# A change to a kernel

A Trainium2 kernel in raw Bass. Each change is traced through the code before it is run; then its result is given, and at the end why.

## The inputs

From the reference program:

~~~python
kernel_name = 'mk_adaln_d1_jaxref_r8_32c2e7'
~~~

The reference program's inputs, by name, type and shape:

~~~text
L0_attn_hidden_states: float32 [2, 1024, 256]
L0_attn_c_attn_w: float32 [256, 768]
L0_attn_c_attn_b: float32 [768]
L0_attn_c_proj_w: float32 [256, 256]
L0_attn_c_proj_b: float32 [256]
L0_attn_cam_gate: float32 [128]
L0_attn_cam_w0: float32 [1]
L0_attn_cam_w1: float32 [1]
L0_ffn_proj1: float32 [1024, 256]
L0_ffn_proj1_bias: float32 [1024]
L0_ffn_proj2: float32 [256, 1024]
L0_ffn_proj2_bias: float32 [256]
L0_ffn_gate_w: float32 [256, 8]
L0_c: float32 [2, 256]
L0_wmod: float32 [256, 1536]
~~~

## The kernel

This version passes the check below. Parts that the changes do not touch are left out, as marked.

~~~python
import concourse.bass as bass
from concourse import mybir
from contextlib import ExitStack
F32 = mybir.dt.float32
F32R = mybir.dt.float32r
ACT = mybir.ActivationFunctionType
ALU = mybir.AluOpType
AX = mybir.AxisListType
P = 128
B, S, E, H = 2, 1024, 256, 1024
DK = 128
EC, HC = E // P, H // P
T = S // P
HALF = 512
TH = HALF // P
QSCALE = 0.25
EPS = 1e-5
DEPTH = 0.5
NV = DK + E
UNITS = 2 * T
C_CT, C_BQ, C_BK, C_BVC, C_BV, C_GATE, C_B1, C_W0, C_W1 = 0, 4, 6, 8, 9, 11, 12, 20, 21
NCOLS = 22
def adaln_block_kernel(nc, x, cols, wmod, w_attn, wv_t, wp, rows, w1_t, w2_t, out):
# ... lines 24 to 27 left out
    with ctx:
        def sb(name, shape, dt=F32, scope=ctx):
            return scope.enter_context(nc.sbuf_tensor(name, shape, dt))
        def sem(name):
            return ctx.enter_context(nc.semaphore(name))
        x_all = sb("x_all", [P, B * T, E])
        ident = sb("ident", [P, P])
        cols_sb = sb("cols_sb", [P, NCOLS])
        exps = sb("exps", [P, EC * B + 1])
        sct = sb("sct", [P, EC, B])
# ... lines 38 to 43 left out
        modc = sb("modc", [P, B, 8])
# ... lines 45 to 54 left out
        xn = sb("xn", [P, TH, E])
        h32 = sb("h32", [P, 2, HALF])
# ... lines 57 to 70 left out
        ht_hi, ht_lo = (sb(f"ht_{n}", [P, EC, S], F32R) for n in ("hi", "lo"))
# ... lines 72 to 84 left out
        s_ps = [ctx.enter_context(nc.psum_tensor(f"s_ps{i}", [P, 2 * HALF], F32)) for i in range(2)]
        t_ps = [ctx.enter_context(nc.psum_tensor(f"t_ps{i}", [P, HALF], F32)) for i in range(2)]
        a_ps = [ctx.enter_context(nc.psum_tensor(f"a_ps{i}", [P, HALF], F32)) for i in range(2)]
        def s_bank(k):
            return s_ps[k // 2][:, (k % 2) * HALF:(k % 2 + 1) * HALF]
        def f(ap):
            return ap.bitcast(F32)
        cols_in, wmod1_in, wmod2_in, wqk_in, wv_in, wvt_in, wp_in, rows_in, w1_in, w2_in = (
            sem(n) for n in ("cols_in", "wmod1_in", "wmod2_in", "wqk_in", "wv_in", "wvt_in", "wp_in", "rows_in",
                             "w1_in", "w2_in"))
        x_in = [sem(f"x_in{i}") for i in range(TH + 2)]
        warm_ready, wv_raw_hi, wv_raw_lo = (sem(n) for n in ("warm_ready", "wv_raw_hi", "wv_raw_lo"))
        bst_first, mv_first, ve_first, rstd_first, xn_first = (
            sem(n) for n in ("bst_first", "mv_first", "ve_first", "rstd_first", "xn_first"))
        const_ready, ident_ready, bias_ready, lw_ready, exps_ready, plus1_ready, recip_ready, sct_ready, silu_ready, \
            mod1_psum, mod2_psum, mod_copied, mod_ready, gate_psum, gate_copied, gates_spread, gate_abs, gate_sign, gate_floor, \
            wvp_psum, row_psum, row_added, const_other, consts_ready, wqk_hi_ready, wqk_lo_ready, \
            wv_hi_ready, wv_lo_ready, wffn_hi, wffn_lo = (
                sem(n) for n in ("const_ready", "ident_ready", "bias_ready", "lw_ready", "exps_ready", "plus1_ready",
                                 "recip_ready", "sct_ready", "silu_ready", "mod1_psum", "mod2_psum", "mod_copied",
                                 "mod_ready", "gate_psum", "gate_copied", "gates_spread", "gate_abs", "gate_sign", "gate_floor",
                                 "wvp_psum", "row_psum", "row_added", "const_other", "consts_ready",
                                 "wqk_hi_ready", "wqk_lo_ready", "wv_hi_ready", "wv_lo_ready", "wffn_hi", "wffn_lo"))
        per = {}
        def lsem(name, n):
            s = sem(name)
            per[s] = n
            return s
        bst_ready, mv_ready, ve_ready, rstd_ready = (
            [lsem(f"{name}{norm}_ready", 2) for norm in (1, 2)] for name in ("bst", "mv", "ve", "rstd"))
        xn_ready = lsem("xn_ready", 4)
        ht_psum = lsem("ht_psum", 8)
        h32_ready = lsem("h32_ready", 8)
        hhi_ready = lsem("hhi_ready", 8)
        hlo_ready = lsem("hlo_ready", 8)
        qk_psum = lsem("qk_psum", 8)
        qk32_ready = lsem("qk32_ready", 8)
# ... lines 122 to 133 left out
        ptlo_ready = lsem("ptlo_ready", 2 * UNITS)
# ... lines 135 to 152 left out
        def wait(eng, s, it, k):
            assert 1 <= k <= per[s]
            eng.wait_ge(s, it * per[s] + k)
        def mm3(o, st_hi, st_lo, mv_hi, mv_lo, first=True, last=True):
            nc.tensor.matmul(o, st_hi, mv_hi, start=first, stop=False)
            nc.tensor.matmul(o, st_hi, mv_lo, start=False, stop=False)
            return nc.tensor.matmul(o, st_lo, mv_hi, start=False, stop=last)
        def fillers(b, s):
            prep = {0: [("gate", 0)], 1: [("mod", 1)], 2: [("row", 0)]} if b == 0 else {}
            work = {0: [("v", 3)] if b else [], 1: [("v", 4)], 2: [("v", 5)], 3: [("v", 6), ("qk", 4)], 4: [("v", 7), ("qk", 5)],
                    5: [("qk", 6)], 6: [("qk", 7)]}
            late = {5 + 2 * p: [("ctx", p)] for p in range(T // 2)}
            return work.get(s, []) + prep.get(s, []) + late.get(s, [])
        A_JOBS = [(0, "wvp", 0)]
# ... lines 167 to 171 left out
        A_READ_OUT = {"v": vlo_ready, "qk": qk32_ready, "ctx": tanh_ready, "pv": o1_ready, "f2": t2_ready,
                      "wvp": wv_lo_ready, "gate": gate_copied, "row": row_added}
        T_JOBS = []
        for b in range(B):
            T_JOBS += [(b, "h", r) for r in range(4)]
            if b == 0:
                T_JOBS += [(0, "mod", 1)]
            T_JOBS += [(b, "p", n) for n in range(2 * UNITS)] + [(b, "h", r) for r in range(4, 8)]
        T_READ_OUT = {"h": h32_ready, "p": ptlo_ready, "mod": mod_copied}
        def a_bank(b, kind, k):
            return a_ps[A_JOBS.index((b, kind, k)) % 2]
        def t_bank(b, kind, k):
            return t_ps[T_JOBS.index((b, kind, k)) % 2]
        def read_out(jobs, signals, job):
            n = jobs.index(job)
            if n < 2:
                return None
            b, kind, k = jobs[n - 2]
            if (b, kind) == (0, "h") and k < 4:
                return hlo_ready, k // 2 * 2 + 2
            s = signals[kind]
            return s, b * per.get(s, 0) + k + 1
        def gelu_of(n):
            return prob[:, (n % 6) // 2, (n % 2) * HALF:(n % 2 + 1) * HALF]
        def own_half(b):
            return slice(b * P // B, (b + 1) * P // B)
        def other_half(b):
            return own_half(B - 1 - b)
        def add_result(eng, e, b, t):
            wait(eng, t2_ready, b, t + 1)
            wait(eng, x2c_ready, b, t + 1)
            xt = x_all[:, b * T + t, :]
            e.tensor_tensor(xt, xt, o1[:, t % 2, :], ALU.add).then_inc(y_ready, 1)
        QK_JOBS = [(0, 0), (2, 0), (2, 1), (0, 1), (1, 0), (3, 0), (1, 1), (3, 1)]
        block = ctx.enter_context(nc.Block())
        @block.sync
        def _(sp):
            def load_x(i, t, n):
                sp.dma_start(x_all[:, t:t + n, :], x_v[:, t:t + n, :]).then_inc(x_in[i], 16)
# ... lines 211 to 214 left out
            load_x(1, 2, 2)
            sp.dma_start(wmod1_raw[:, :, :], wm[:, :, 0:2 * E]).then_inc(wmod1_in, 16)
            sp.dma_start(wattn_raw[:, :, 0:2 * E], wa[:, :, 0:2 * E]).then_inc(wqk_in, 16)
            sp.dma_start(wvt_raw[:, :, :], wv_t.rearrange("(c p) n -> p c n", p=P)).then_inc(wvt_in, 16)
# ... lines 219 to 242 left out
        def _(pool):
            G = nc.gpsimd
# ... lines 245 to 260 left out
            def inv_std_pair(h, g):
                n = slice(h * TH + 2 * g, h * TH + 2 * g + 2)
                pool.wait_ge(ve_ready[0] if g else ve_first, h + 1)
                G.tensor_tensor(rstd[:, n], ve[:, n], minus_half[:, 0:2], ALU.pow)\
                    .then_inc(rstd_ready[0] if g else rstd_first, 1)
            def wqk_low(i):
                pool.wait_ge(wqk_hi_ready, i + 1)
                for k in range(EC):
                    src, hi, lo = (a[:, k, :].rearrange("p (v m n) -> p v m n", m=EC, n=P)[:, :, i, :]
                                   for a in (wattn_raw[:, :, 0:2 * E], wqk_hi, wqk_lo))
                    last = G.tensor_tensor(lo, src, f(hi), ALU.subtract)
                last.then_inc(wqk_lo_ready, 1)
            def inv_std(b, n):
                h = slice((n % 2) * TH, (n % 2 + 1) * TH)
                wait(pool, ve_ready[n // 2], b, n % 2 + 1)
                G.tensor_tensor(rstd[:, h], ve[:, h], minus_half[:, :], ALU.pow).then_inc(rstd_ready[n // 2], 1)
            def divide_by_sum(b, u):
                wait(pool, rinv_ready, b, u + 1)
                G.tensor_scalar(prob[:, u % 3, :], prob[:, u % 3, :], rinv[:, u:u + 1], 1.0,
                                ALU.mult, ALU.mult).then_inc(pnorm_ready, 1)
            def split_ffn(n):
                src, hi, lo, arrived = (w1_raw, w1_hi, w1_lo, w1_in) if n < 4 else (w2_raw, w2_hi, w2_lo, w2_in)
                src, hi, lo = (a[:, :, :].rearrange("p c n -> p (c n)")[:, (n % 4) * HALF:(n % 4 + 1) * HALF]
                               for a in (src, hi, lo))
                pool.wait_ge(arrived, 16)
                G.tensor_scalar(hi, src, 1.0, 1.0, ALU.mult, ALU.mult).then_inc(wffn_hi, 1)
                pool.wait_ge(wffn_hi, n + 1)
                G.tensor_tensor(lo, src, f(hi), ALU.subtract).then_inc(wffn_lo, 1)
            def attn_const(b, t):
                pool.wait_ge(consts_ready, 1)
                wait(pool, xn_ready, b, 1 + t // TH)
                xt = x_all[:, b * T + t, :]
                G.tensor_tensor(xt, xt, consts[:, b, 0, :], ALU.add).then_inc(xc_ready, 1)
            def attn_residual(b, t):
                wait(pool, o1_ready, b, t + 1)
                wait(pool, xc_ready, b, t + 1)
                xt = x_all[:, b * T + t, :]
                G.tensor_tensor(xt, xt, o1[:, t % 2, :], ALU.add).then_inc(x2_ready, 1)
            def ffn_const(b, t):
                wait(pool, xn_ready, b, 3 + t // TH)
                xt = x_all[:, b * T + t, :]
                G.tensor_tensor(xt, xt, consts[:, b, 1, :], ALU.add).then_inc(x2c_ready, 1)
            def floor_gates():
                pool.wait_ge(gate_copied, 1)
                G.tensor_scalar(gate_sgn, gate_own, 0.0, -0.5, ALU.is_ge, ALU.add).then_inc(gate_sign, 1)
                pool.wait_ge(gate_sign, 1)
                G.tensor_tensor(gate_own, gate_own, gate_sgn, ALU.mult).then_inc(gate_abs, 1)
                pool.wait_ge(gate_abs, 1)
                G.tensor_scalar(gate_own, gate_own, 4.0, 0.5, ALU.mult, ALU.max).then_inc(gate_floor, 1)
                pool.wait_ge(gate_floor, 1)
                G.tensor_tensor(gate_own, gate_own, gate_sgn, ALU.mult).then_inc(gate_floor, 1)
            def finish_consts():
                pool.wait_ge(row_added, 1)
                pool.wait_ge(gates_spread, 16 * 2 * B)
                G.tensor_tensor(consts[:, 1, :, :], consts[:, 0, :, :], gates[:, 1, :, :], ALU.mult).then_inc(const_other, 1)
                pool.wait_ge(const_other, 1)
                G.tensor_tensor(consts[:, 0, :, :], consts[:, 0, :, :], gates[:, 0, :, :], ALU.mult).then_inc(consts_ready, 1)
# ... lines 318 to 369 left out
        def _(act):
            A = nc.scalar.activation
            act.wait_ge(cols_in, 16)
            A(exps[:, 0:EC * B], cols_sb[:, C_CT:C_CT + EC * B], ACT.Exp, scale=-1.0).then_inc(exps_ready, 1)
            act.wait_ge(lw_ready, 1)
            A(exps[:, EC * B:EC * B + 1], lw_arg[:, :], ACT.Exp, scale=-1.0).then_inc(exps_ready, 1)
            def wqk_high(i):
                for k in range(EC):
                    src, hi = (a[:, k, :].rearrange("p (v m n) -> p v m n", m=EC, n=P)[:, :, i, :]
                               for a in (wattn_raw[:, :, 0:2 * E], wqk_hi))
                    last = A(hi, src, ACT.Copy)
                last.then_inc(wqk_hi_ready, 1)
            def affine(b, r):
                wait(act, ht_psum, b, r + 1)
                if r >= 2 or b:
                    act.wait_ge(hlo_ready, b * 8 + r - 1)
                act.wait_ge(mod_ready, 1 + r // 4)
                v = 4 * (r // 4) + r % 2
                A(h32[:, r % 2, :], t_bank(b, "h", r)[:, :], ACT.Identity,
                  scale=modc[:, b, v + 2:v + 3], bias=modc[:, b, v:v + 1]).then_inc(h32_ready, 1)
            def h_high(r):
                if r % 2:
                    wait(act, ht_psum, 0, r + 1)
                    act.wait_ge(mod_ready, 1)
                else:
                    wait(act, h32_ready, 0, r + 1)
                c, n = r % 2, slice(r // 2 * HALF, (r // 2 + 1) * HALF)
                A(ht_hi[:, c, n], t_bank(0, "h", r)[:, :], ACT.Identity,
                  scale=modc[:, 0, c + 2:c + 3], bias=modc[:, 0, c:c + 1]).then_inc(hhi_ready, 1)
            def qk_bias(b, j):
                m, h = QK_JOBS[j]
                wait(act, qk_psum, b, j + 1)
                if j >= 3:
                    wait(act, qklo_ready, b, j - 2)
                src = s_bank(j) if j < 4 else a_bank(b, "qk", j)[:, :]
                if m < 2:
                    a = A(f32s[:, j % 3, :], src, ACT.Identity, scale=QSCALE, bias=bq_scaled[:, m:m + 1])
                else:
                    a = A(f32s[:, j % 3, :], src, ACT.Identity, bias=cols_sb[:, C_BK + m - 2:C_BK + m - 1])
                a.then_inc(qk32_ready, 1)
            def qk_high(j):
                m, h = QK_JOBS[j]
                scale, bias = (QSCALE, bq_scaled[:, m:m + 1]) if m < 2 else (1.0, cols_sb[:, C_BK + m - 2:C_BK + m - 1])
                A((q_hi if m < 2 else k_hi)[:, m % 2, h * HALF:(h + 1) * HALF], s_bank(j), ACT.Identity,
                  scale=scale, bias=bias).then_inc(qkhi_ready, 1)
            def v_high(b, t):
                wait(act, v_psum, b, t + 1)
                A(v_hi[:, t, :], a_bank(b, "v", t)[:, 0:NV], ACT.Copy).then_inc(vhi_ready, 1)
            def prob_high(b, u):
                for g in range(2):
                    wait(act, t_psum, b, 2 * u + g + 1)
                    if b == 0 and u == 0:
                        act.wait_ge(wv_lo_ready, 1)
                        act.wait_ge(wqk_lo_ready, 2)
                    A(pt_hi[:, (u // 2) % 2, 4 * g:4 * g + 4, (u % 2) * P:(u % 2 + 1) * P],
                      t_bank(b, "p", 2 * u + g)[:, :].rearrange("p (t n) -> p t n", n=P),
                      ACT.Copy).then_inc(pthi_ready, 1)
            def softmax_exp(b, u):
                wait(act, nmax_ready, b, u + 1)
                if b and u < 3:
                    wait(act, glo_ready, b - 1, 2 * HC)
                if u >= 3:
                    wait(act, t_psum, b, 2 * (u - 2))
                A(prob[:, u % 3, :], s_ps[u % 2][:, :], ACT.Exp, bias=nmax[:, u:u + 1],
                  accum_out=rsum[:, u:u + 1]).then_inc(exp_ready, 1)
            def cam_tanh(b, p):
                wait(act, ctx_psum, b, p + 1)
                if p >= 2:
                    wait(act, qplo_ready, b, p - 1)
                A(th[:, p % 2, :], a_bank(b, "ctx", p)[:, 0:2 * P], ACT.Tanh,
                  scale=cols_sb[:, C_GATE:C_GATE + 1], bias=gate_bias[:, :]).then_inc(tanh_ready, 1)
            def copy_gates():
                act.wait_ge(gate_psum, 1)
                A(gate_own[:, :], a_bank(0, "gate", 0)[:, :], ACT.Copy).then_inc(gate_copied, 1)
            def gelu(b, n):
                wait(act, f1_psum, b, n + 1)
                if n >= 6:
                    wait(act, glo_ready, b, n - 5)
                A(gelu_of(n), s_bank(n % 4), ACT.Gelu,
                  bias=cols_sb[:, C_B1 + n % HC:C_B1 + n % HC + 1]).then_inc(gelu_ready, 1)
                wait(act, gelu_ready, b, n + 1)
                A(gt_hi[:, n % HC, :], gelu_of(n), ACT.Copy).then_inc(ghi_ready, 1)
            act.wait_ge(wqk_in, 16)
            wqk_high(0)
            h_high(1)
            h_high(0)
            wqk_high(1)
            act.wait_ge(wv_in, 16)
            A(wv_hi[:, :, 0:DK], wattn_raw[:, :, 2 * E:2 * E + DK], ACT.Copy).then_inc(wv_raw_hi, 1)
            act.wait_ge(wvp_psum, 1)
            A(wv_hi[:, :, DK:NV], a_bank(0, "wvp", 0)[:, :].rearrange("p (c n) -> p c n", c=EC), ACT.Copy)\
                .then_inc(wv_hi_ready, 1)
# ... lines 462 to 464 left out
            v_high(0, 0)
            qk_high(1)
            h_high(3)
            h_high(2)
            v_high(0, 1)
            v_high(0, 2)
            for b in range(B):
# ... lines 472 to 514 left out
        def _(dve):
            V = nc.vector
            V.memset(f32s[:, 0, 0:2 * P], 0.0).then_inc(warm_ready, 1)
            def pair_stats(h, g):
                t0 = h * TH + 2 * g
                dve.wait_ge(x_in[2 * h + g], 16)
                for t in range(t0, t0 + 2):
                    last = V.bn_stats(bst[:, t, :], x_all[:, t, :])
                last.then_inc(bst_ready[0] if g else bst_first, 1)
                dve.wait_ge(bst_ready[0] if g else bst_first, h + 1)
                for t in range(t0, t0 + 2):
                    last = V.bn_aggr(mv[:, t, :], bst[:, t, :])
                last.then_inc(mv_ready[0] if g else mv_first, 1)
                if h == 0 and g == 0:
                    dve.wait_ge(plus1_ready, 1)
                    V.reciprocal(exps[:, :], exps[:, :]).then_inc(recip_ready, 1)
                dve.wait_ge(mv_ready[0] if g else mv_first, h + 1)
                V.tensor_scalar(ve[:, t0:t0 + 2], mv[:, t0:t0 + 2, 1], EPS, None, ALU.add)\
                    .then_inc(ve_ready[0] if g else ve_first, 1)
            def pair_norm(h, g):
                t0 = h * TH + 2 * g
                dve.wait_ge(rstd_ready[0] if g else rstd_first, h + 1)
                if h and g == 0:
                    dve.wait_ge(ht_psum, 2)
                for t in range(t0, t0 + 2):
                    last = V.tensor_scalar(xn[:, t % TH, :], x_all[:, t, :], mv[:, t, 0:1], rstd[:, t:t + 1],
                                           ALU.subtract, ALU.mult)
                last.then_inc(xn_ready if g else xn_first, 1)
            def h_full(r):
                c = r % 2
                wait(dve, ht_psum, 0, r + 1)
                dve.wait_ge(mod_ready, 1)
                if c:
                    wait(dve, hhi_ready, 0, r)
                if r >= 2:
                    wait(dve, hlo_ready, 0, 2)
                V.tensor_scalar(h32[:, c, :], t_bank(0, "h", r)[:, :], modc[:, 0, c + 2:c + 3], modc[:, 0, c:c + 1],
                                ALU.mult, ALU.add).then_inc(h32_ready, 1)
            def h_low(r):
                wait(dve, h32_ready, 0, r // 2 * 2 + 2)
                wait(dve, hhi_ready, 0, (2, 1, 4, 3)[r])
                dst = (slice(None), r % 2, slice(r // 2 * HALF, (r // 2 + 1) * HALF))
                V.tensor_tensor(ht_lo[dst], h32[:, r % 2, :], f(ht_hi[dst]), ALU.subtract).then_inc(hlo_ready, 1)
            def qk_low(j):
                m, h = QK_JOBS[j]
                hi, lo = (q_hi, q_lo) if m < 2 else (k_hi, k_lo)
                dst = (slice(None), m % 2, slice(h * HALF, (h + 1) * HALF))
                wait(dve, qk32_ready, 0, j + 1)
                wait(dve, qkhi_ready, 0, j + 1)
                V.tensor_tensor(lo[dst], f32s[:, j % 3, :], f(hi[dst]), ALU.subtract).then_inc(qklo_ready, 1)
            def norm_stats(b, n):
                h = n % 2
# ... lines 567 to 580 left out
            def norm_apply(b, n):
                h = n % 2
                wait(dve, rstd_ready[n // 2], b, n % 2 + 1)
                if n or b:
                    dve.wait_ge(ht_psum, b * 8 + 2 * n)
                for t in range(TH):
                    j = h * TH + t
                    last = V.tensor_scalar(xn[:, t, :], x_all[:, b * T + j, :], mv[:, j, 0:1], rstd[:, j:j + 1],
                                           ALU.subtract, ALU.mult)
                last.then_inc(xn_ready, 1)
            def h_split(b, r):
                h, c = (r // 2) % 2, r % 2
                wait(dve, h32_ready, b, r + 1)
                if b == 0 and r == 4:
                    dve.wait_ge(wffn_lo, 8)
                dst = (slice(None), c, slice(h * HALF, (h + 1) * HALF))
                V.tensor_copy(ht_hi[dst], h32[:, r % 2, :]).then_inc(hhi_ready, 1)
                wait(dve, hhi_ready, b, r + 1)
                V.tensor_tensor(ht_lo[dst], h32[:, r % 2, :], f(ht_hi[dst]), ALU.subtract).then_inc(hlo_ready, 1)
            def qk_split(b, j):
                m, h = QK_JOBS[j]
                hi, lo = (q_hi, q_lo) if m < 2 else (k_hi, k_lo)
                dst = (slice(None), m % 2, slice(h * HALF, (h + 1) * HALF))
                wait(dve, qk32_ready, b, j + 1)
                V.tensor_copy(hi[dst], f32s[:, j % 3, :]).then_inc(qkhi_ready, 1)
                wait(dve, qkhi_ready, b, j + 1)
                V.tensor_tensor(lo[dst], f32s[:, j % 3, :], f(hi[dst]), ALU.subtract).then_inc(qklo_ready, 1)
            def v_low(b, t):
                wait(dve, vhi_ready, b, t + 1)
                V.tensor_tensor(v_lo[:, t, :], a_bank(b, "v", t)[:, 0:NV], f(v_hi[:, t, :]), ALU.subtract)\
                    .then_inc(vlo_ready, 1)
            def q_update(b, p):
                dst = (slice(None), 0, slice(2 * P * p, 2 * P * (p + 1)))
                t = th[:, p % 2, :]
                wait(dve, tanh_ready, b, p + 1)
                V.scalar_tensor_tensor(t, t, lw_scaled[:, :], f(q_lo[dst]), ALU.mult, ALU.add).then_inc(qcam_ready, 1)
                wait(dve, qcam_ready, b, 2 * p + 1)
                V.tensor_tensor(t, t, f(q_hi[dst]), ALU.add).then_inc(qcam_ready, 1)
                wait(dve, qcam_ready, b, 2 * p + 2)
                V.tensor_copy(q_hi[dst], t).then_inc(qphi_ready, 1)
                wait(dve, qphi_ready, b, p + 1)
                V.tensor_tensor(q_lo[dst], t, f(q_hi[dst]), ALU.subtract).then_inc(qplo_ready, 1)
            def prob_low(b, u):
                for g in range(2):
                    wait(dve, pthi_ready, b, 2 * u + g + 1)
                    dst = (slice(None), (u // 2) % 2, slice(4 * g, 4 * g + 4), slice((u % 2) * P, (u % 2 + 1) * P))
                    V.tensor_tensor(pt_lo[dst], t_bank(b, "p", 2 * u + g)[:, :].rearrange("p (t n) -> p t n", n=P),
                                    f(pt_hi[dst]), ALU.subtract).then_inc(ptlo_ready, 1)
            def row_max(b, u):
                wait(dve, s_psum, b, u + 1)
                V.tensor_reduce(nmax[:, u:u + 1], s_ps[u % 2][:, :], AX.X, ALU.max, negate=True).then_inc(nmax_ready, 1)
            def row_recip(b, u):
                wait(dve, exp_ready, b, u + 1)
                V.reciprocal(rinv[:, u:u + 1], rsum[:, u:u + 1]).then_inc(rinv_ready, 1)
            def attn_gated(b, i):
                wait(dve, pv_psum, b, i + 1)
                if i >= 2:
                    wait(dve, x2_ready, b, i - 1)
                elif b:
                    wait(dve, y_ready, b - 1, T - 1 + i)
                elif i == 0:
                    dve.wait_ge(gates_spread, 16 * 2 * B)
                V.scalar_tensor_tensor(o1[:, i % 2, :], a_bank(b, "pv", i)[:, 0:E], rinv[:, T + i:T + i + 1],
                                       gates[:, b, 0, :], ALU.mult, ALU.mult).then_inc(o1_ready, 1)
            def ffn_gated(b, i):
                wait(dve, f2_psum, b, i + 1)
                if i >= 2:
                    wait(dve, y_ready, b, i - 1)
                else:
                    wait(dve, x2_ready, b, T - 1 + i)
                V.tensor_tensor(o1[:, i % 2, :], a_bank(b, "f2", i)[:, 0:E], gates[:, b, 1, :], ALU.mult)\
                    .then_inc(t2_ready, 1)
            def gelu_low(b, n):
                wait(dve, ghi_ready, b, n + 1)
                V.tensor_tensor(gt_lo[:, n % HC, :], gelu_of(n), f(gt_hi[:, n % HC, :]), ALU.subtract)\
                    .then_inc(glo_ready, 1)
            def mod_columns(n):
                dve.wait_ge((mod1_psum, mod2_psum)[n], 1)
                V.tensor_copy(modc[:, :, 4 * n:4 * n + 4],
                              (t_bank(0, "mod", 1) if n else s_bank(3))[:, 0:8].rearrange("p (b v) -> p b v", b=B))\
                    .then_inc(mod_copied, 1)
                dve.wait_ge(mod_copied, n + 1)
                c = modc[:, :, 4 * n + 2:4 * n + 4]
                V.tensor_scalar(c, c, 1.0, None, ALU.add).then_inc(mod_ready, 1)
            pair_stats(0, 0)
            pair_stats(0, 1)
            pair_norm(0, 0)
            pair_norm(0, 1)
            mod_columns(0)
            h_full(0)
            h_full(1)
            h_low(1)
            h_low(0)
# ... lines 674 to 679 left out
            pair_norm(1, 1)
            qk_low(0)
            v_low(0, 0)
            h_full(2)
            h_full(3)
            h_low(3)
            h_low(2)
# ... lines 687 to 689 left out
            for b in range(B):
# ... lines 691 to 697 left out
                for s in range(UNITS + 2):
# ... lines 699 to 712 left out
                    if s < UNITS:
                        for kind, k in fillers(b, s):
# ... lines 715 to 718 left out
                            if kind == "ctx":
                                q_update(b, k)
                            if kind == "mod":
                                mod_columns(k)
                            if kind == "row":
                                dve.wait_ge(rows_in, 16)
                                dve.wait_ge(row_psum, 1)
                                V.tensor_tensor(consts[:, 0, 0, :], a_bank(0, "row", 0)[:, 0:E], consts[:, 0, 0, :],
                                                ALU.add).then_inc(row_added, 1)
                    if s == UNITS - 2:
                        norm_stats(b, 2)
# ... lines 730 to 766 left out
        def _(pe):
            M = nc.tensor.matmul
            def a_free(b, kind, k):
                if (w := read_out(A_JOBS, A_READ_OUT, (b, kind, k))) is not None:
                    pe.wait_ge(*w)
            def t_free(b, kind, k):
                if (w := read_out(T_JOBS, T_READ_OUT, (b, kind, k))) is not None:
                    pe.wait_ge(*w)
            def modulation(n):
                pe.wait_ge((wmod1_in, wmod2_in)[n], 16)
                pe.wait_ge(sct_ready, 1)
                if n:
                    t_free(0, "mod", n)
                o = (t_bank(0, "mod", 1) if n else s_bank(3))[:, 0:8].rearrange("p (b v) -> p b v", b=B)
                for v in range(4):
                    w, col = (wmod1_raw, v * P) if n == 0 else (wmod2_raw, E + v * P)
                    for k in range(EC):
                        last = M(o[:, :, v], w[:, k, col:col + P], sct[:, k, :], start=k == 0, stop=k == EC - 1)
                last.then_inc((mod1_psum, mod2_psum)[n], 1)
            def gate_rows():
                pe.wait_ge(wmod2_in, 16)
                pe.wait_ge(silu_ready, 1)
                a_free(0, "gate", 0)
                for v, col in enumerate((0, 3 * E)):
                    for k in range(EC):
                        last = M(a_bank(0, "gate", 0)[:, v * E:(v + 1) * E],
                                 scb[:, k, :, :].rearrange("p b n -> p (b n)"), wmod2_raw[:, k, col:col + E],
                                 start=k == 0, stop=k == EC - 1)
                last.then_inc(gate_psum, 1)
            def warm_up(n):
                pe.wait_ge(warm_ready, 1)
                for _ in range(n):
                    M(s_bank(2)[:, 0:2 * P], f32s[:, 0, 0:P], f32s[:, 0, 0:2 * P], start=True, stop=True)
            def pair_transpose(g):
                pe.wait_ge(xn_ready if g else xn_first, 1)
                for r in range(EC):
                    for t in range(2 * g, 2 * g + 2):
                        last = nc.tensor.transpose(t_bank(0, "h", r)[:, t * P:(t + 1) * P],
                                                   xn[:, t, r * P:(r + 1) * P], ident[:, :])
                    if g:
                        last.then_inc(ht_psum, 1)
            def high_high(j, k):
                m, h = QK_JOBS[j]
                wait(pe, hhi_ready, 0, 2 * h + 2 - k)
                M(s_bank(j), wqk_hi[:, k, m * P:(m + 1) * P], ht_hi[:, k, h * HALF:(h + 1) * HALF], start=k == 1, stop=False)
            def low_high(j, k):
                m, h = QK_JOBS[j]
                M(s_bank(j), wqk_lo[:, k, m * P:(m + 1) * P], ht_hi[:, k, h * HALF:(h + 1) * HALF], start=False, stop=False)
            def high_low(j, k):
                m, h = QK_JOBS[j]
                wait(pe, hlo_ready, 0, 2 * h + 2 - k)
                last = M(s_bank(j), wqk_hi[:, k, m * P:(m + 1) * P], ht_lo[:, k, h * HALF:(h + 1) * HALF],
                         start=False, stop=k == 0)
                if k == 0:
                    last.then_inc(qk_psum, 1)
            def first_half():
                pe.wait_ge(wqk_hi_ready, 1)
                for k in (1, 0):
                    high_high(0, k)
                    high_high(1, k)
                pe.wait_ge(wqk_lo_ready, 1)
                for k in (1, 0):
                    low_high(0, k)
                    low_high(1, k)
                fold_projection()
                for k in (1, 0):
                    high_low(0, k)
                    high_low(1, k)
            def second_half():
                pe.wait_ge(mod_copied, 1)
                for k in (1, 0):
                    high_high(2, k)
                for k in (1, 0):
                    low_high(2, k)
                for k in (1, 0):
                    high_high(3, k)
                for k in (1, 0):
                    high_low(2, k)
                for k in (1, 0):
                    low_high(3, k)
                for k in (1, 0):
                    high_low(3, k)
            def fold_projection():
                pe.wait_ge(wvt_in, 16)
                pe.wait_ge(wp_in, 16)
                o = a_bank(0, "wvp", 0)
                for m in range(EC):
                    for k in range(EC):
                        last = M(o[:, m * E:(m + 1) * E], wvt_raw[:, k, m * P:(m + 1) * P], wp_raw[:, k, :],
                                 start=k == 0, stop=k == EC - 1)
                last.then_inc(wvp_psum, 1)
            def bias_row():
                pe.wait_ge(bias_ready, 1)
                a_free(0, "row", 0)
                for k in range(EC):
                    last = M(a_bank(0, "row", 0)[:, 0:E], bvb[:, k, :], wp_raw[:, k, :], start=k == 0, stop=k == EC - 1)
                last.then_inc(row_psum, 1)
            def h_transpose(b, r):
                wait(pe, xn_ready, b, r // 2 + 1)
                t_free(b, "h", r)
                c = r % 2
                for t in range(TH):
                    last = nc.tensor.transpose(t_bank(b, "h", r)[:, t * P:(t + 1) * P], xn[:, t, c * P:(c + 1) * P],
                                               ident[:, :])
                last.then_inc(ht_psum, 1)
# ... lines 872 to 888 left out
            def first_value():
                a_free(0, "v", 0)
                n, o = slice(0, P), a_bank(0, "v", 0)[:, 0:NV]
                pe.wait_ge(wv_hi_ready, 1)
                for k in range(EC):
                    M(o, ht_hi[:, k, n], wv_hi[:, k, :], start=k == 0, stop=False)
                    M(o, ht_lo[:, k, n], wv_hi[:, k, :], start=False, stop=False)
                pe.wait_ge(wv_raw_lo, 1)
                pe.wait_ge(wv_lo_ready, 1)
                for k in range(EC):
                    last = M(o, ht_hi[:, k, n], wv_lo[:, k, :], start=False, stop=k == EC - 1)
                last.then_inc(v_psum, 1)
            def v_project(b, t):
                wait(pe, hlo_ready, b, 2 * (t // TH) + 2)
                a_free(b, "v", t)
                n = slice(t * P, (t + 1) * P)
                for k in range(EC):
                    last = mm3(a_bank(b, "v", t)[:, 0:NV], ht_hi[:, k, n], ht_lo[:, k, n], wv_hi[:, k, :],
                               wv_lo[:, k, :], k == 0, k == EC - 1)
                last.then_inc(v_psum, 1)
# ... lines 909 to 929 left out
            def transpose_probs(b, u):
                wait(pe, pnorm_ready if u < T else exp_ready, b, u + 1)
                for g in range(2):
                    t_free(b, "p", 2 * u + g)
                    for t in range(4):
                        c = (4 * g + t) * P
                        last = nc.tensor.transpose(t_bank(b, "p", 2 * u + g)[:, t * P:(t + 1) * P],
                                                   prob[:, u % 3, c:c + P], ident[:, :])
                    last.then_inc(t_psum, 1)
            def cam_context(b, p):
                if p == 0:
                    wait(pe, vlo_ready, b, T)
                wait(pe, ptlo_ready, b, 4 * p + 4)
                a_free(b, "ctx", p)
                for t in range(T):
                    last = mm3(a_bank(b, "ctx", p)[:, 0:2 * P], v_hi[:, t, 0:DK], v_lo[:, t, 0:DK],
                               pt_hi[:, p % 2, t, :], pt_lo[:, p % 2, t, :], t == 0, t == T - 1)
                last.then_inc(ctx_psum, 1)
            def attend(b, i):
                u = T + i
                wait(pe, ptlo_ready, b, 2 * u + 2)
                a_free(b, "pv", i)
                n = slice((u % 2) * P, (u % 2 + 1) * P)
                for t in range(T):
                    last = mm3(a_bank(b, "pv", i)[:, 0:E], pt_hi[:, (u // 2) % 2, t, n], pt_lo[:, (u // 2) % 2, t, n],
                               v_hi[:, t, DK:NV], v_lo[:, t, DK:NV], t == 0, t == T - 1)
                last.then_inc(pv_psum, 1)
            def ffn_up(b, n):
                h, c = n // HC, n % HC
                if c == 0:
                    wait(pe, hlo_ready, b, 6 + 2 * h)
                if n < 4:
                    wait(pe, exp_ready, b, UNITS - 1 + n // 2)
# ... lines 963 to 969 left out
            def ffn_down(b, i, c0, c1):
                if c0 == 0:
                    a_free(b, "f2", i)
                n = slice((i % TH) * P, (i % TH + 1) * P)
                for c in range(c0, c1):
                    if i % TH == 0:
                        wait(pe, glo_ready, b, (i // TH) * HC + c + 1)
                    last = mm3(a_bank(b, "f2", i)[:, 0:E], gt_hi[:, c, n], gt_lo[:, c, n], w2_hi[:, c, :],
                               w2_lo[:, c, :], c == 0, c == HC - 1)
                if c1 == HC:
                    last.then_inc(f2_psum, 1)
            warm_up(6)
            modulation(0)
            pe.wait_ge(ident_ready, 1)
            pair_transpose(0)
            pair_transpose(1)
            warm_up(2)
            first_half()
            first_value()
            v_project(0, 1)
            h_transpose(0, 2)
            h_transpose(0, 3)
            v_project(0, 2)
            for b in range(B):
                if b == 0:
# ... lines 995 to 1000 left out
                for s in range(UNITS + 2):
# ... lines 1002 to 1005 left out
                    if s < UNITS:
                        for kind, k in fillers(b, s):
# ... lines 1008 to 1011 left out
                            if kind == "ctx":
                                cam_context(b, k)
                            if kind == "mod":
                                modulation(k)
                            if kind == "gate":
                                gate_rows()
                            if kind == "row":
# ... lines 1019 to 1051 left out
def kernel(L0_attn_hidden_states, L0_attn_c_attn_w, L0_attn_c_attn_b, L0_attn_c_proj_w, L0_attn_c_proj_b,
# ... lines 1053 to 1057 left out
    def columns(v):
        return np.asarray(v).reshape(-1, P).T
# ... lines 1060 to 1064 left out
        np.broadcast_to(np.asarray(L0_attn_cam_w0), (P, 1)), np.broadcast_to(np.asarray(L0_attn_cam_w1), (P, 1))], axis=1)
# ... lines 1066 to 1079 left out
    args = [nc.dram_tensor(n, a.shape, mybir.dt.from_np(a.dtype), kind="ExternalInput").ap() for n, a in arrays.items()]
    out = nc.dram_tensor("out", (B, S, E), F32, kind="ExternalOutput").ap()
# ... lines 1082 to 1085 left out
~~~

## The check

Each version is built for the chip and then run in the instruction-level simulator with its race detector on. The run must end, and the outputs must be finite and agree with the reference within bounds. A version can fail by a data race, a semaphore race, a deadlock, NaN or inf, wrong values, a read of memory that it has not written, or a refusal by the build. The simulator fills memory that was never written with NaN and refuses most reads of bytes that still belong to an earlier tile.

## Change 1, to the kernel above

~~~diff
--- before.py
+++ after.py
@@ -97,15 +97,16 @@
         bst_first, mv_first, ve_first, rstd_first, xn_first = (
             sem(n) for n in ("bst_first", "mv_first", "ve_first", "rstd_first", "xn_first"))
         const_ready, ident_ready, bias_ready, lw_ready, exps_ready, plus1_ready, recip_ready, sct_ready, silu_ready, \
-            mod1_psum, mod2_psum, mod_copied, mod_ready, gate_psum, gate_copied, gates_spread, gate_abs, gate_sign, gate_floor, \
+            mod1_psum, mod2_psum, mod_ready, gate_psum, gate_copied, gates_spread, gate_abs, gate_sign, gate_floor, \
             wvp_psum, row_psum, row_added, const_other, consts_ready, wqk_hi_ready, wqk_lo_ready, \
             wv_hi_ready, wv_lo_ready, wffn_hi, wffn_lo = (
                 sem(n) for n in ("const_ready", "ident_ready", "bias_ready", "lw_ready", "exps_ready", "plus1_ready",
-                                 "recip_ready", "sct_ready", "silu_ready", "mod1_psum", "mod2_psum", "mod_copied",
+                                 "recip_ready", "sct_ready", "silu_ready", "mod1_psum", "mod2_psum",
                                  "mod_ready", "gate_psum", "gate_copied", "gates_spread", "gate_abs", "gate_sign", "gate_floor",
                                  "wvp_psum", "row_psum", "row_added", "const_other", "consts_ready",
                                  "wqk_hi_ready", "wqk_lo_ready", "wv_hi_ready", "wv_lo_ready", "wffn_hi", "wffn_lo"))
         per = {}
+        hhi_act, hhi_dve, h32_act, h32_dve = (sem(n) for n in ("hhi_act", "hhi_dve", "h32_act", "h32_dve"))
         def lsem(name, n):
             s = sem(name)
             per[s] = n
@@ -114,8 +115,7 @@
             [lsem(f"{name}{norm}_ready", 2) for norm in (1, 2)] for name in ("bst", "mv", "ve", "rstd"))
         xn_ready = lsem("xn_ready", 4)
         ht_psum = lsem("ht_psum", 8)
-        h32_ready = lsem("h32_ready", 8)
-        hhi_ready = lsem("hhi_ready", 8)
+        h32_ready, hhi_ready = sem("h32_ready"), sem("hhi_ready")
         hlo_ready = lsem("hlo_ready", 8)
         qk_psum = lsem("qk_psum", 8)
         qk32_ready = lsem("qk32_ready", 8)
@@ -157,6 +157,11 @@
             nc.tensor.matmul(o, st_hi, mv_hi, start=first, stop=False)
             nc.tensor.matmul(o, st_hi, mv_lo, start=False, stop=False)
             return nc.tensor.matmul(o, st_lo, mv_hi, start=False, stop=last)
+        def h_count(b, r):
+            assert b or r >= 4
+            return 8 * b + r - 3
+        def first_t(r):
+            return {1: 1, 0: 2, 3: 3, 2: 4}[r]
         def fillers(b, s):
             prep = {0: [("gate", 0)], 1: [("mod", 1)], 2: [("row", 0)]} if b == 0 else {}
             work = {0: [("v", 3)] if b else [], 1: [("v", 4)], 2: [("v", 5)], 3: [("v", 6), ("qk", 4)], 4: [("v", 7), ("qk", 5)],
@@ -177,7 +182,7 @@
             if b == 0:
                 T_JOBS += [(0, "mod", 1)]
             T_JOBS += [(b, "p", n) for n in range(2 * UNITS)] + [(b, "h", r) for r in range(4, 8)]
-        T_READ_OUT = {"h": h32_ready, "p": ptlo_ready, "mod": mod_copied}
+        T_READ_OUT = {"p": ptlo_ready}
         def a_bank(b, kind, k):
             return a_ps[A_JOBS.index((b, kind, k)) % 2]
         def t_bank(b, kind, k):
@@ -189,8 +194,17 @@
             b, kind, k = jobs[n - 2]
             if (b, kind) == (0, "h") and k < 4:
                 return hlo_ready, k // 2 * 2 + 2
+            if kind == "h":
+                return h32_ready, h_count(b, k)
+            if kind == "mod":
+                return mod_ready, 3
             s = signals[kind]
             return s, b * per.get(s, 0) + k + 1
+        MOD_N = 64
+        def mod_bank(n, c):
+            return t_bank(0, "mod", 1) if n else (a_ps[1][:, :], s_bank(3))[c]
+        def mod_psum(n, c):
+            return mod_bank(n, c)[:, 0:4 * MOD_N].rearrange("p (v a b) -> p a b v", b=B, v=4)[:, 0, :, :]
         def gelu_of(n):
             return prob[:, (n % 6) // 2, (n % 2) * HALF:(n % 2 + 1) * HALF]
         def own_half(b):
@@ -383,19 +397,23 @@
                 wait(act, ht_psum, b, r + 1)
                 if r >= 2 or b:
                     act.wait_ge(hlo_ready, b * 8 + r - 1)
-                act.wait_ge(mod_ready, 1 + r // 4)
+                act.wait_ge(mod_ready, 3 if r >= 4 else 2)
                 v = 4 * (r // 4) + r % 2
                 A(h32[:, r % 2, :], t_bank(b, "h", r)[:, :], ACT.Identity,
                   scale=modc[:, b, v + 2:v + 3], bias=modc[:, b, v:v + 1]).then_inc(h32_ready, 1)
             def h_high(r):
-                if r % 2:
-                    wait(act, ht_psum, 0, r + 1)
-                    act.wait_ge(mod_ready, 1)
-                else:
-                    wait(act, h32_ready, 0, r + 1)
+                wait(act, ht_psum, 0, first_t(r))
+                act.wait_ge(mod_ready, 1)
                 c, n = r % 2, slice(r // 2 * HALF, (r // 2 + 1) * HALF)
                 A(ht_hi[:, c, n], t_bank(0, "h", r)[:, :], ACT.Identity,
-                  scale=modc[:, 0, c + 2:c + 3], bias=modc[:, 0, c:c + 1]).then_inc(hhi_ready, 1)
+                  scale=modc[:, 0, c + 2:c + 3], bias=modc[:, 0, c:c + 1]).then_inc(hhi_act, 1)
+            def h_full_act(r):
+                c = r % 2
+                act.wait_ge(hhi_dve, r // 2 + 1)
+                if r >= 2:
+                    wait(act, hlo_ready, 0, 2)
+                A(h32[:, c, :], t_bank(0, "h", r)[:, :], ACT.Identity,
+                  scale=modc[:, 0, c + 2:c + 3], bias=modc[:, 0, c:c + 1]).then_inc(h32_act, 1)
             def qk_bias(b, j):
                 m, h = QK_JOBS[j]
                 wait(act, qk_psum, b, j + 1)
@@ -452,7 +470,7 @@
             act.wait_ge(wqk_in, 16)
             wqk_high(0)
             h_high(1)
-            h_high(0)
+            h_full_act(0)
             wqk_high(1)
             act.wait_ge(wv_in, 16)
             A(wv_hi[:, :, 0:DK], wattn_raw[:, :, 2 * E:2 * E + DK], ACT.Copy).then_inc(wv_raw_hi, 1)
@@ -465,7 +483,7 @@
             v_high(0, 0)
             qk_high(1)
             h_high(3)
-            h_high(2)
+            h_full_act(2)
             v_high(0, 1)
             v_high(0, 2)
             for b in range(B):
@@ -540,19 +558,22 @@
                     last = V.tensor_scalar(xn[:, t % TH, :], x_all[:, t, :], mv[:, t, 0:1], rstd[:, t:t + 1],
                                            ALU.subtract, ALU.mult)
                 last.then_inc(xn_ready if g else xn_first, 1)
+            def h_high_dve(r):
+                c, n = r % 2, slice(r // 2 * HALF, (r // 2 + 1) * HALF)
+                wait(dve, ht_psum, 0, first_t(r))
+                dve.wait_ge(mod_ready, 2)
+                V.tensor_scalar(ht_hi[:, c, n], t_bank(0, "h", r)[:, :], modc[:, 0, c + 2:c + 3], modc[:, 0, c:c + 1],
+                                ALU.mult, ALU.add).then_inc(hhi_dve, 1)
             def h_full(r):
                 c = r % 2
-                wait(dve, ht_psum, 0, r + 1)
-                dve.wait_ge(mod_ready, 1)
-                if c:
-                    wait(dve, hhi_ready, 0, r)
+                dve.wait_ge(hhi_act, r // 2 + 1)
                 if r >= 2:
                     wait(dve, hlo_ready, 0, 2)
                 V.tensor_scalar(h32[:, c, :], t_bank(0, "h", r)[:, :], modc[:, 0, c + 2:c + 3], modc[:, 0, c:c + 1],
-                                ALU.mult, ALU.add).then_inc(h32_ready, 1)
+                                ALU.mult, ALU.add).then_inc(h32_dve, 1)
             def h_low(r):
-                wait(dve, h32_ready, 0, r // 2 * 2 + 2)
-                wait(dve, hhi_ready, 0, (2, 1, 4, 3)[r])
+                dve.wait_ge(h32_dve if r % 2 else h32_act, r // 2 + 1)
+                dve.wait_ge(hhi_act if r % 2 else hhi_dve, r // 2 + 1)
                 dst = (slice(None), r % 2, slice(r // 2 * HALF, (r // 2 + 1) * HALF))
                 V.tensor_tensor(ht_lo[dst], h32[:, r % 2, :], f(ht_hi[dst]), ALU.subtract).then_inc(hlo_ready, 1)
             def qk_low(j):
@@ -590,12 +611,12 @@
                 last.then_inc(xn_ready, 1)
             def h_split(b, r):
                 h, c = (r // 2) % 2, r % 2
-                wait(dve, h32_ready, b, r + 1)
+                dve.wait_ge(h32_ready, h_count(b, r))
                 if b == 0 and r == 4:
                     dve.wait_ge(wffn_lo, 8)
                 dst = (slice(None), c, slice(h * HALF, (h + 1) * HALF))
                 V.tensor_copy(ht_hi[dst], h32[:, r % 2, :]).then_inc(hhi_ready, 1)
-                wait(dve, hhi_ready, b, r + 1)
+                dve.wait_ge(hhi_ready, h_count(b, r))
                 V.tensor_tensor(ht_lo[dst], h32[:, r % 2, :], f(ht_hi[dst]), ALU.subtract).then_inc(hlo_ready, 1)
             def qk_split(b, j):
                 m, h = QK_JOBS[j]
@@ -654,20 +675,22 @@
                 wait(dve, ghi_ready, b, n + 1)
                 V.tensor_tensor(gt_lo[:, n % HC, :], gelu_of(n), f(gt_hi[:, n % HC, :]), ALU.subtract)\
                     .then_inc(glo_ready, 1)
-            def mod_columns(n):
-                dve.wait_ge((mod1_psum, mod2_psum)[n], 1)
-                V.tensor_copy(modc[:, :, 4 * n:4 * n + 4],
-                              (t_bank(0, "mod", 1) if n else s_bank(3))[:, 0:8].rearrange("p (b v) -> p b v", b=B))\
-                    .then_inc(mod_copied, 1)
-                dve.wait_ge(mod_copied, n + 1)
-                c = modc[:, :, 4 * n + 2:4 * n + 4]
-                V.tensor_scalar(c, c, 1.0, None, ALU.add).then_inc(mod_ready, 1)
+            def mod_part(src, dst, scale, shift):
+                V.tensor_copy(dst[:, :, shift], src[:, :, shift])
+                V.tensor_scalar(dst[:, :, scale], src[:, :, scale], 1.0, None, ALU.add).then_inc(mod_ready, 1)
+            def mod_columns_first(c):
+                dve.wait_ge(mod1_psum, 2 - c)
+                mod_part(mod_psum(0, c), modc, slice(c + 2, c + 3), slice(c, c + 1))
+            def mod_columns_second():
+                dve.wait_ge(mod2_psum, 1)
+                mod_part(mod_psum(1, 0), modc[:, :, 4:8], slice(2, 4), slice(0, 2))
             pair_stats(0, 0)
             pair_stats(0, 1)
             pair_norm(0, 0)
             pair_norm(0, 1)
-            mod_columns(0)
-            h_full(0)
+            mod_columns_first(1)
+            mod_columns_first(0)
+            h_high_dve(0)
             h_full(1)
             h_low(1)
             h_low(0)
@@ -680,7 +703,7 @@
             pair_norm(1, 1)
             qk_low(0)
             v_low(0, 0)
-            h_full(2)
+            h_high_dve(2)
             h_full(3)
             h_low(3)
             h_low(2)
@@ -719,7 +742,7 @@
                             if kind == "ctx":
                                 q_update(b, k)
                             if kind == "mod":
-                                mod_columns(k)
+                                mod_columns_second()
                             if kind == "row":
                                 dve.wait_ge(rows_in, 16)
                                 dve.wait_ge(row_psum, 1)
@@ -772,17 +795,20 @@
             def t_free(b, kind, k):
                 if (w := read_out(T_JOBS, T_READ_OUT, (b, kind, k))) is not None:
                     pe.wait_ge(*w)
-            def modulation(n):
-                pe.wait_ge((wmod1_in, wmod2_in)[n], 16)
-                pe.wait_ge(sct_ready, 1)
-                if n:
-                    t_free(0, "mod", n)
-                o = (t_bank(0, "mod", 1) if n else s_bank(3))[:, 0:8].rearrange("p (b v) -> p b v", b=B)
-                for v in range(4):
+            def modulation(n, parts):
+                for v in parts:
+                    o = mod_bank(n, v % 2)
                     w, col = (wmod1_raw, v * P) if n == 0 else (wmod2_raw, E + v * P)
                     for k in range(EC):
-                        last = M(o[:, :, v], w[:, k, col:col + P], sct[:, k, :], start=k == 0, stop=k == EC - 1)
-                last.then_inc((mod1_psum, mod2_psum)[n], 1)
+                        last = M(o[:, v * MOD_N:(v + 1) * MOD_N], w[:, k, col:col + P],
+                                 sct[:, k, :].rearrange("p (a b) -> p a b", a=1).to_broadcast([P, MOD_N // B, B]),
+                                 start=k == 0, stop=k == EC - 1)
+                return last
+            def modulation_second():
+                pe.wait_ge(wmod2_in, 16)
+                pe.wait_ge(sct_ready, 1)
+                t_free(0, "mod", 1)
+                modulation(1, range(4)).then_inc(mod2_psum, 1)
             def gate_rows():
                 pe.wait_ge(wmod2_in, 16)
                 pe.wait_ge(silu_ready, 1)
@@ -797,17 +823,27 @@
                 pe.wait_ge(warm_ready, 1)
                 for _ in range(n):
                     M(s_bank(2)[:, 0:2 * P], f32s[:, 0, 0:P], f32s[:, 0, 0:2 * P], start=True, stop=True)
-            def pair_transpose(g):
+            def pair_transpose(g, r):
                 pe.wait_ge(xn_ready if g else xn_first, 1)
-                for r in range(EC):
-                    for t in range(2 * g, 2 * g + 2):
-                        last = nc.tensor.transpose(t_bank(0, "h", r)[:, t * P:(t + 1) * P],
-                                                   xn[:, t, r * P:(r + 1) * P], ident[:, :])
-                    if g:
-                        last.then_inc(ht_psum, 1)
+                for t in range(2 * g, 2 * g + 2):
+                    last = nc.tensor.transpose(t_bank(0, "h", r)[:, t * P:(t + 1) * P],
+                                               xn[:, t, r * P:(r + 1) * P], ident[:, :])
+                if g:
+                    last.then_inc(ht_psum, 1)
+            def modulate_and_transpose():
+                pe.wait_ge(wmod1_in, 16)
+                pe.wait_ge(sct_ready, 1)
+                modulation(0, (1, 3)).then_inc(mod1_psum, 1)
+                pe.wait_ge(ident_ready, 1)
+                pair_transpose(0, 1)
+                modulation(0, (0,))
+                pair_transpose(1, 1)
+                modulation(0, (2,)).then_inc(mod1_psum, 1)
+                pair_transpose(0, 0)
+                pair_transpose(1, 0)
             def high_high(j, k):
                 m, h = QK_JOBS[j]
-                wait(pe, hhi_ready, 0, 2 * h + 2 - k)
+                pe.wait_ge(hhi_act if k else hhi_dve, h + 1)
                 M(s_bank(j), wqk_hi[:, k, m * P:(m + 1) * P], ht_hi[:, k, h * HALF:(h + 1) * HALF], start=k == 1, stop=False)
             def low_high(j, k):
                 m, h = QK_JOBS[j]
@@ -833,7 +869,7 @@
                     high_low(0, k)
                     high_low(1, k)
             def second_half():
-                pe.wait_ge(mod_copied, 1)
+                pe.wait_ge(mod_ready, 2)
                 for k in (1, 0):
                     high_high(2, k)
                 for k in (1, 0):
@@ -979,16 +1015,13 @@
                 if c1 == HC:
                     last.then_inc(f2_psum, 1)
             warm_up(6)
-            modulation(0)
-            pe.wait_ge(ident_ready, 1)
-            pair_transpose(0)
-            pair_transpose(1)
+            modulate_and_transpose()
             warm_up(2)
             first_half()
             first_value()
             v_project(0, 1)
+            h_transpose(0, 3)
             h_transpose(0, 2)
-            h_transpose(0, 3)
             v_project(0, 2)
             for b in range(B):
                 if b == 0:
@@ -1012,7 +1045,7 @@
                             if kind == "ctx":
                                 cam_context(b, k)
                             if kind == "mod":
-                                modulation(k)
+                                modulation_second()
                             if kind == "gate":
                                 gate_rows()
                             if kind == "row":
~~~

### Trace

1. Hunks in order.
- Semaphores: `mod_copied` goes. `hhi_act`, `hhi_dve`, `h32_act` and `h32_dve` arrive. `h32_ready` and `hhi_ready` leave `per`.
- `h_count`, `first_t`; `T_READ_OUT` keeps only "p"; `read_out` gains cases for "h" and "mod".
- `mod_bank`/`mod_psum`: first modulation in `a_ps[1]` and `s_bank(3)`, 64 columns per v.
- ACT: `affine` thresholds, `h_high` for odd r only, new `h_full_act` for r = 0, 2.
- DVE: new `h_high_dve` for r = 0, 2; `h_full`, `h_low` and `h_split` waits; `mod_part`, `mod_columns_first`, `mod_columns_second`.
- PE: `modulation(n, parts)`, `modulate_and_transpose`, `pair_transpose(g, r)`, `high_high` waits, `second_half` wait, `h_transpose(0, 3)` before `(0, 2)`.

2. Modulation layout. The moving operand is `sct[:, k, :]` viewed as [P,1,2] and broadcast to [P,32,2], 64 columns with column 2a+b. The output is `o[:, v*64:(v+1)*64]`, 256 bytes at offset 256v bytes, inside one 2 KiB bank. `mod_psum` splits 256 columns as (v a b) with strides 64, 2, 1 and takes a=0, so it reads columns 64v+b. For v=3, b=1 that is 193, which is written. The operand is F32 as before. Output [P,64] against moving [P,32,2] agrees in element count; whether the builder wants equal ranks is not printed. That stays a small residual risk.

3. Do `start` flags spoil earlier v groups? `s_bank(3)` gets v=1 (k=0 start, k=1 stop), then v=3 with a new start. The Trainium skill's PSUM page says a start clears bits over the bank, not data, and v=1 is already complete. In `a_ps[1]`, v=0 completes before v=2. Values stay.

4. First modulation handshake. PE: v=1,3, then `mod1_psum`=1; v=0; v=2, then 2. DVE `mod_columns_first(1)` waits 2-1=1 and reads `s_bank(3)` columns of v=1,3. Meanwhile PE writes `a_ps[1]` and the t banks, which are other banks. `mod_columns_first(0)` waits 2 and reads v=0,2. Destinations are modc 1 and 3, then 0 and 2, for both b. `mod_ready` goes 1, 2.

5. The `tensor_copy` in `mod_part` carries no increment. Can a reader pass before it lands? The following `tensor_scalar` on the same engine carries it. The VectorE page says the next op does not start until the pipe empties, but also warns this is no data fence without a semaphore. Each consumer waits for `mod_ready` on that later op, directly, by an earlier wait of its engine or through `hhi_dve`, and one intervening op plus semaphore sits between the copy and the reader. The two ops touch disjoint columns, so neither needs the other. Closed.

6. Is `a_ps[1]` free for the first modulation, and released afterwards? No earlier writer is printed. The next PE writes to any a bank are `fold_projection`, which does not call `a_free`, and `first_value`, where `read_out` returns None and `a_free` adds no wait. Before both, PE passes `high_high(0, 0)` with `pe.wait_ge(hhi_dve, 1)`. That increment comes from `h_high_dve(0)`, which DVE issues after `dve.wait_ge(mod_ready, 2)`. So both modulation reads are finished, whichever bank comes first. `s_bank(3)` is next written in `second_half` behind `pe.wait_ge(mod_ready, 2)`. Closed.

7. First half, banks `t_ps[0]` (r=0) and `t_ps[1]` (r=1). `ht_psum` becomes 1 at `pair_transpose(1, 1)` and 2 at `pair_transpose(1, 0)`; `first_t` gives 1:1, 0:2. ACT `h_high(1)` waits ht_psum 1 and mod_ready 1, using modc 3 and 1. DVE `h_high_dve(0)` waits 2 and 2. `h_full(1)` waits hhi_act 1, so it reads `t_ps[1]` after ACT has. `h_full_act(0)` waits hhi_dve 1, so it reads `t_ps[0]` after DVE, and inherits mod_ready 2. No two engines share a bank at once.

8. `h_low(1)` waits h32_dve 1 and hhi_act 1; `h_low(0)` waits h32_act 1 and hhi_dve 1. Each matches the writers of `h32[:, c]` and `ht_hi[:, c]`. hlo_ready goes 1 (chunk 1), 2 (chunk 0), as `high_low` wants with 2h+2-k = 1, 2. `high_high` uses hhi_act for chunk 1 and hhi_dve for chunk 0, with h+1.

9. xn reuse: `pair_norm(1, 0)` waits ht_psum 2, now after `pair_transpose(1, 0)`, the last xn reader of four. Good.

10. Second half. PE does r=3, then r=2. `t_free` for 3 looks at h1, for 2 at h0; both give `hlo_ready` 2. Reaching 2 means both lows ran, and those waited for all four bank reads. ht_psum is 3 for r=3 and 4 for r=2, as `first_t`. `h_high(3)` waits 3, `h_high_dve(2)` waits 4. `h_full(3)` waits hhi_act 2, `h_full_act(2)` waits hhi_dve 2, and both wait hlo_ready 2 before overwriting h32. `h_low(3)` and `h_low(2)` then want 2 of each. PE's job-2 and job-3 `high_high` waits want 2, with h=1.

11. Cycle check. ACT stands at `h_full_act(0)` until DVE finishes `h_high_dve(0)`. DVE needs only PE's four pair transposes and modulation, which need `sct_ready`, `ident_ready`, xn and loads. DVE then needs ACT's `h_high(1)`, already issued. In the second half DVE passes `qk_low(0)` and `v_low(0, 0)` before `h_high_dve(2)`; `v_high(0, 0)` and `qk_high(1)` stand before `h_full_act(2)` on ACT. Lines 462-464 are left out but precede as before. PE's transposes need xn_ready 2 from `pair_norm(1, 1)`, earlier on DVE. No cycle.

12. Renumbered counts. `h32_ready` is now incremented only by `affine`: (0,4) is 1 = 4-3, (0,7) is 4, (1,0) is 5 = 8-3, (1,7) is 12. `hhi_ready` comes only from `h_split`, same numbers. T_JOBS: mod is index 4, p0 5, h4 37. For mod, jobs[2] is h2, giving hlo_ready 4; p1 gives `mod_ready, 3`, reached after `mod_columns_second`; h6 looks at h4, count 1; (1,h,0) at index 41 looks at (0,h,6), count 3; (1,h,2) gives 5. The assert never meets b=0, r<4.

13. Does `affine(0, 4)` overwrite `h32[:, 0]` before `h_low(2)` reads it? hlo_ready ≥ 3 alone covers only `h_low(3)`. But `mod_ready` ≥ 3 comes from DVE's second modulation, after `h_low(2)` on that in-order engine. Closed. For b=1, r<4, mod_ready 2 suffices, as modc 0..3 holds both b. `mod_columns_second` writes modc 4..7 through `modc[:, :, 4:8]`, matching v=4,5 and v+2.

14. Each new semaphore has one incrementing engine. `h32_ready` lost its second incrementer. Numerically, hi from DVE and h32 from ACT may differ by a rounding, but lo = h32 - hi absorbs it, so hi+lo still represents h32. For r=1, 3 the roles are swapped with the same effect.

15. Left-out users of `mod1_psum` or of waits on `hhi_ready` through `wait` (ffn_up, norm_stats, qk_project, scores, the omitted pool and sync lines) cannot be judged here.

16. The riskiest new access is the first modulation borrowing `a_ps[1]` with no wait from `a_free` for the next user. It is closed by `pe.wait_ge(hhi_act if k else hhi_dve, h + 1)` behind DVE's `dve.wait_ge(mod_ready, 2)`. No fault was found; what remains is builder acceptance of the broadcast operand. The forecast is a pass.

Verdict before the run: it passes the check (chance of passing: 87 in 100).

### Result

The version passed the check.

## Why change 1 passed

A near version failed with a data race:

~~~text
PsumBankConflict: PSUM bank conflict (core 0): DVE READ(s_ps1) and the earlier PE WRITE(s_ps1) both use PSUM bank 3, partitions 0-31, and nothing orders them: the earlier instruction is PE instruction #18 and engine DVE is only synchronized with PE instructions through #10.
Prior Instruction I-1819 :  PE Matmult out=[dt.float32@s_ps1_set+640:[[1024, 128], [1, 64]]] in=[dt.float32@sct_set+2:[[4, 128], [0, 32], [1, 2]], dt.float32@wmod1_raw_set+768:[[1024, 128], [1, 128]]] start_tensor_calc=False stop_tensor_calc=True tile_size=(128, 128) tile_position=(0, 0)  update:S[mod1_psum]++1
[cut]
~~~

From that version to this one:

~~~diff
--- before.py
+++ after.py
@@ -202,7 +202,8 @@
             return s, b * per.get(s, 0) + k + 1
         MOD_N = 64
-        def mod_psum(n):
-            bank = t_bank(0, "mod", 1) if n else s_bank(3)
-            return bank[:, 0:4 * MOD_N].rearrange("p (v a b) -> p a b v", b=B, v=4)[:, 0, :, :]
+        def mod_bank(n, c):
+            return t_bank(0, "mod", 1) if n else (a_ps[1][:, :], s_bank(3))[c]
+        def mod_psum(n, c):
+            return mod_bank(n, c)[:, 0:4 * MOD_N].rearrange("p (v a b) -> p a b v", b=B, v=4)[:, 0, :, :]
         def gelu_of(n):
             return prob[:, (n % 6) // 2, (n % 2) * HALF:(n % 2 + 1) * HALF]
@@ -680,8 +681,8 @@
             def mod_columns_first(c):
                 dve.wait_ge(mod1_psum, 2 - c)
-                mod_part(mod_psum(0), modc, slice(c + 2, c + 3), slice(c, c + 1))
+                mod_part(mod_psum(0, c), modc, slice(c + 2, c + 3), slice(c, c + 1))
             def mod_columns_second():
                 dve.wait_ge(mod2_psum, 1)
-                mod_part(mod_psum(1), modc[:, :, 4:8], slice(2, 4), slice(0, 2))
+                mod_part(mod_psum(1, 0), modc[:, :, 4:8], slice(2, 4), slice(0, 2))
             pair_stats(0, 0)
             pair_stats(0, 1)
@@ -796,6 +797,6 @@
                     pe.wait_ge(*w)
             def modulation(n, parts):
-                o = t_bank(0, "mod", 1) if n else s_bank(3)
                 for v in parts:
+                    o = mod_bank(n, v % 2)
                     w, col = (wmod1_raw, v * P) if n == 0 else (wmod2_raw, E + v * P)
                     for k in range(EC):
~~~

The easiest place to break is the first modulation. PE signals `mod1_psum` after v = 1, 3 and then goes on to v = 0 and v = 2, while DVE, past `dve.wait_ge(mod1_psum, 2 - c)` with c = 1, already reads the first pair. Nothing orders that read against the later matmuls.

The line that keeps it right is `return t_bank(0, "mod", 1) if n else (a_ps[1][:, :], s_bank(3))[c]`. Odd v land in `s_bank(3)` and even v in `a_ps[1]`, so DVE reads one bank while PE writes another.

In the near version every v went to `s_bank(3)`. Its message names a DVE read of `s_ps1` against a PE write at `s_ps1_set+640`: `s_bank(3)` starts at 512, and 640 - 512 = 128 = 2 * 64, so the write is v = 2. Its update of `mod1_psum` fits that. DVE had synchronized only through an earlier PE instruction. The columns differ, but the bank and partitions are shared.

The rule stands in the message and in the Trainium skill's PSUM page: engines are kept apart by bank and quadrant, not by address.

The borrowed `a_ps[1]` is safe for its next user because PE passes `pe.wait_ge(hhi_act if k else hhi_dve, h + 1)` for `hhi_dve` first, and DVE issues that increment after `dve.wait_ge(mod_ready, 2)`.

The trace in hindsight. The forecast was right. Step 4 decided it ("which are other banks"), and step 6 closed the reuse of `a_ps[1]`.

Step 8's "Each matches the writers" holds for both `h_low(1)` and `h_low(0)`. No number was found false: 256v bytes, column 193, T_JOBS indices 4, 5, 37 and 41, and counts 1, 4, 5 and 12 recount correctly.

The result settles step 2's doubt whether the build takes the broadcast operand. Step 15 and part of step 11 rested on left-out lines. Step 5's unsignalled `tensor_copy` passed the simulator; on a chip, not run.

To carry over. When a producer signals part of a PSUM result and keeps computing, check that the remaining writes go to another bank or quadrant than the one the consumer reads, or that a wait orders them against that read, and that any bank borrowed for this is released before its next writer.
